# A change to a kernel

A Trainium2 kernel in Tile for eight cores. Each change is traced through the code before it is run; then its result is given, and at the end why.

## The inputs

From the reference program:

~~~python
kernel_name = 'mk_flamingo_gated_d1_seqx_r4_59e8da'
~~~

The reference program's inputs, by name, type and shape, before any split over the cores:

~~~text
x: bfloat16 [4, 512, 512]
fside_BxS2xS2_0: bfloat16 [4, 512, 512]
ctx_1024: bfloat16 [4, 512, 256]
g_xattn: bfloat16 [1]
g_ffn: bfloat16 [1]
L0_ffn_gate_w: bfloat16 [16, 512]
L0_ffn_w_gate: bfloat16 [16, 512, 352]
L0_ffn_w_up: bfloat16 [16, 512, 352]
L0_ffn_w_down: bfloat16 [16, 352, 512]
L0_ffn_ws_gate: bfloat16 [512, 704]
L0_ffn_ws_up: bfloat16 [512, 704]
L0_ffn_ws_down: bfloat16 [704, 512]
~~~

## The kernel

This version passes the check below. Parts that the changes do not touch are left out, as marked.

~~~python
import concourse.bass as bass
from concourse import mybir
from concourse.libnrt import ArmIdentity, get_dma_mask_from_physical
F32 = mybir.dt.float32
BF = mybir.dt.bfloat16
F16 = mybir.dt.float16
I32 = mybir.dt.int32
U32 = mybir.dt.uint32
ALU = mybir.AluOpType
AF = mybir.ActivationFunctionType
AX = mybir.AxisListType
E = mybir.EngineType
GROUPS = [list(range(8))]
CORES = ("core_a", "core_b", "hbm")
PAIRS = ("core_a", "core_b")
EPS = 1e-6
LN_EPS = 1e-5
MAGIC = 1536.0
BIG = 2048.0
ROWS = 2304
MCH = [(0, 128), (128, 128), (256, 96)]
SCH = [(0, 128), (128, 128), (256, 128), (384, 128), (512, 128), (640, 64)]
def input_shard_spec():
    return {
        "x": (PAIRS, "hbm", None),
        "fside_BxS2xS2_0": (PAIRS, None, None),
        "ctx_1024": (PAIRS, None, None),
        "L0_ffn_w_gate": (CORES, None, None),
        "L0_ffn_w_up": (CORES, None, None),
        "L0_ffn_w_down": (CORES, None, None),
    }
def kernel(tc, ins, outs):
    nc = tc.nc
    V, S, G, T = nc.vector, nc.scalar, nc.gpsimd, nc.tensor
    x_in, w_in, dw_in = ins["x"], ins["fside_BxS2xS2_0"], ins["ctx_1024"]
    out = outs[0]
    phys = {ArmIdentity(k, n=128).logical: k for k in range(128)}
    def after(ins_, *events):
        for e in events:
            tc.add_manual_dep(
                ins_.ins, e.ins.name,
                mybir.DependencyInfo(mybir.DependencyClass.Sync, mybir.DependencyReason.DATA),
                reason="load order",
            )
        return ins_
    with (
        tc.sbuf_pool(name="const", bufs=1) as cp,
        tc.sbuf_pool(name="wts", bufs=1) as wp,
        tc.sbuf_pool(name="work", bufs=1) as sp,
        tc.sbuf_pool(name="rot", bufs=2) as rp,
        tc.psum_pool(name="ps", bufs=7) as pp,
        tc.psum_pool(name="fin", bufs=1) as fp,
        tc.manual_schedule(engines={E.PE, E.Activation, E.DVE, E.Pool, E.SP}),
    ):
        def st(shape, dt=F32, name=None, pool=None, **k):
            return (pool or sp).tile(shape, dt, name=name, **k)
        def ps(shape, dt=F32):
            return pp.tile(shape, dt, name="ps", tag="ps")
        def fl(t):
            return t[:].rearrange("p a b -> p (a b)")
        pid = nc.partition_id()
        x_sb = st([128, 2, 512], BF, "x_sb", wp)
        for j in range(2):
            nc.sync.dma_start(out=x_sb[:, j], in_=x_in[0, j * 128:(j + 1) * 128])
        w_sb = st([128, 4, 512], BF, "w_sb", wp)
        for c in range(2):
            nc.sync.dma_start(out=w_sb[:, 2 * c:2 * c + 2], in_=w_in[0, 256 * c:256 * c + 256].rearrange("(c p) d -> p c d", p=128))
        dw_sb = st([128, 4, 256], BF, "dw_sb", wp)
        nc.sync.dma_start(out=dw_sb[:], in_=dw_in[0].rearrange("(c p) i -> p c i", p=128))
        gw_sb = st([16, 512], BF, "gw_sb", wp)
        nc.sync.dma_start(out=gw_sb[:], in_=ins["L0_ffn_gate_w"][:, :])
        gx_sb = st([128, 2], BF, "gx_sb", wp)
        nc.sync.dma_start(out=gx_sb[:, 0:1], in_=ins["g_xattn"][:].rearrange("(o k) -> o k", o=1).broadcast_to([128, 1]))
        nc.sync.dma_start(out=gx_sb[:, 1:2], in_=ins["g_ffn"][:].rearrange("(o k) -> o k", o=1).broadcast_to([128, 1]))
        xg = nc.dram_tensor("xg", [2560, 528], BF)
        yp = nc.dram_tensor("yp", [ROWS, 512], BF)
        e255d = nc.dram_tensor("e255d", [16, 512], BF)
        amx_all = st([128, 8, 8], F32, "amx_all")
        ama_all = st([128, 8, 4], F32, "ama_all")
        m_all = st([128, 8, 32], F16, "m_all")
        parts = [st([128, 8, 256], BF, f"parts{q}") for q in range(4)]
        fin_all = [st([128, 8, 256], BF, f"fin_all{q}") for q in range(4)]
        zero = st([128, 1056], BF, "zero", cp)
        V.memset(zero[:, 0:512], 0.0)
        lneps = st([128, 1], F32, "lneps", cp)
        V.memset(lneps[:], LN_EPS)
        warm = st([128, 1], F32, "warm", cp)
        def table(f):
            S.activation(warm[:], lneps[:], f)
        table(AF.Sqrt)
        iota_i = st([128, 128], I32, "iota_i", cp)
        G.iota(iota_i[:], pattern=[[1, 128]], base=0, channel_multiplier=0)
        col_i = st([128, 1], I32, "col_i", cp)
        G.iota(col_i[:], pattern=[[0, 1]], base=0, channel_multiplier=1)
        iota_f = st([128, 128], F32, "iota_f", cp)
        V.tensor_copy(iota_f[:], iota_i[:])
        col = st([128, 1], F32, "col", cp)
        V.tensor_copy(col[:], col_i[:])
        id32 = st([128, 128], F32, "id32", cp)
        V.tensor_scalar(out=id32[:], in0=iota_f[:], scalar1=col[:], scalar2=None, op0=ALU.is_equal)
        idb = st([128, 128], BF, "idb", cp)
        V.tensor_copy(idb[:], id32[:])
        id16 = st([128, 128], F16, "id16", cp)
        S.copy(id16[:], id32[:])
        hot = fp.tile([128, 512], F32, name="hot")
        def heat(n, cols=512):
            for _ in range(n):
                T.matmul(hot[:, 0:cols], zero[:, 0:128], zero[:, 0:cols], start=True, stop=True)
        heat(6)
        cc_ctx = tc.collective(
            replica_groups=GROUPS, sems=15,
            shared_outs=[amx_all[:], ama_all[:], xg[:, :], m_all[:], e255d[:, :]]
            + [t[:] for t in parts] + [t[:] for t in fin_all],
        )
        with cc_ctx as cc:
            sems = cc.sems
            def send(i, dst, src, **kind):
                return cc.remote_dma_broadcast_einops(dst, src, remote_sem=sems[i], **kind)
            def bcast(i, dst, src, **kind):
                inc = send(i, dst, src, **kind)
                return cc.wait_inc(sems[i], inc, acquire=[dst])
            def stats(src, j, mv):
                b6 = rp.tile([128, 6], F32, name="b6")
                V.bn_stats(out=b6[:], in_=src)
                V.bn_aggr(out=mv[:, j], in_=b6[:])
            def rowbc(colt, n, b=None, lo=0):
                b = b or ps([128, n, 128])
                for c in range(n):
                    T.transpose(b[:, lo + c], colt[:, lo + c:lo + c + 1].broadcast_to([128, 128]), id32[:])
                return b
            utri = st([128, 128], F16, "utri", cp)
            G.tensor_scalar(out=utri[:], in0=iota_f[:], scalar1=col[:], scalar2=None, op0=ALU.is_gt)
            ones = st([128, 128], F16, "ones", cp)
            G.memset(ones[:], 1.0)
            nbig = st([128, 128], F16, "nbig", cp)
            G.tensor_scalar(out=nbig[:], in0=id32[:], scalar1=-BIG, scalar2=None, op0=ALU.mult)
            ut32 = st([32, 32], F16, "ut32", cp)
            G.tensor_copy(ut32[:], utri[0:32, 0:32])
            G.memset(ut32[0:16, 16:32], 0.0)
            vi = st([128, 16], I32, "vi", cp)
            G.iota(vi[:].rearrange("p (r j) -> p r j", j=2), pattern=[[128, 8], [1280, 2]], base=-1024, channel_multiplier=1)
            vc = st([128, 16], F32, "vc", cp)
            G.tensor_copy(vc[:], vi[:])
            di = st([128, 2], I32, "di", cp)
            G.iota(di[:], pattern=[[128, 2]], base=0, channel_multiplier=1)
            dump = st([128, 2], F32, "dump", cp)
            G.tensor_copy(dump[:], di[:])
            prevm = st([128, 64], F16, "prevm", cp)
            G.memset(prevm[:], 0.0)
            for r in range(1, 8):
                G.memset(prevm[:, r * 8:r * 8 + r], 1.0)
            iotaL = st([128, 128, 16], F16, "iotaL", cp)
            def iota_part(i):
                G.tensor_scalar(out=iotaL[:, 32 * i:32 * i + 32], in0=iota_i[:, 32 * i:32 * i + 32].unsqueeze(2).broadcast_to([128, 32, 16]), scalar1=-BIG, scalar2=None, op0=ALU.add)
            iota_part(0)
            iota_part(1)
            mv = st([128, 2, 2], F32, "mv")
            sd = st([128, 2], F32, "sd")
            rs = st([128, 2], F32, "rs")
            xn = st([128, 2, 512], F32, "xn")
            ax = st([128, 2, 512], F32, "ax")
            aw = st([128, 4, 512], BF, "aw")
            amx = st([128, 2, 4], F32, "amx")
            for j in range(2):
# ... lines 165 to 167 left out
            for j in range(2):
                V.reciprocal(rs[:, j:j + 1], sd[:, j:j + 1])
                V.tensor_scalar(out=xn[:, j], in0=x_sb[:, j], scalar1=mv[:, j, 0:1], scalar2=rs[:, j:j + 1], op0=ALU.subtract, op1=ALU.mult)
                p = ps([128, 4, 128])
                for c in range(4):
                    T.transpose(p[:, c], xn[:, j, c * 128:(c + 1) * 128], id32[:])
                pT.append(p)
            heat(4)
            for c in range(2):
                S.activation(aw[:, 2 * c:2 * c + 2], w_sb[:, 2 * c:2 * c + 2], AF.Abs)
            ta = st([128, 2, 512], BF, "ta")
            V.tensor_tensor(out=ta[:, 0], in0=aw[:, 0], in1=aw[:, 1], op=ALU.max)
            V.tensor_reduce(out=amx[:, 0], in_=pT[0][:], axis=AX.X, op=ALU.max, apply_absolute_value=True)
            V.tensor_reduce(out=amx[:, 1], in_=pT[1][:], axis=AX.X, op=ALU.max, apply_absolute_value=True)
            got1 = bcast(0, amx_all[:], fl(amx), repeat="R p f -> S p R f")
            G.memset(zero[:, 512:1056], 0.0)
            iota_part(2)
            for j in range(2):
                S.activation(ax[:, j], xn[:, j], AF.Abs)
            adw = st([128, 4, 256], BF, "adw")
            S.activation(adw[:], dw_sb[:], AF.Abs)
            t1w = st([128, 512], BF, "t1w")
            V.tensor_tensor(out=ta[:, 1], in0=aw[:, 2], in1=aw[:, 3], op=ALU.max)
            V.tensor_tensor(out=t1w[:], in0=ta[:, 0], in1=ta[:, 1], op=ALU.max)
            def colmax_t(t, n):
                p = ps([128, n, 128], BF)
                for c in range(n):
                    T.transpose(p[:, c], t[:, c * 128:(c + 1) * 128], idb[:])
                return p
            def colmax(p, n, name):
                m = st([128, n], F32, name + "m")
                V.tensor_reduce(out=m[:], in_=p[:], axis=AX.X, op=ALU.max)
                m1 = st([128, n], F32, name + "m1")
                V.tensor_scalar(out=m1[:], in0=m[:], scalar1=EPS, scalar2=None, op0=ALU.max)
                r = st([128, n], F32, name + "r")
                V.reciprocal(r[:], m1[:])
                return r
            gwc = st([16, 512], F32, "gwc", cp)
            gsum = st([16, 1], F32, "gsum", cp)
            gmean = st([16, 1], F32, "gmean", cp)
            gwT = st([128, 4, 16], F32, "gwT", cp)
            cp_ = colmax_t(t1w, 4)
            gjunk = st([16, 512], BF, "gjunk", cp)
            S.activation(gjunk[:], gw_sb[:], AF.Copy, accum_out=gsum[:])
            wr = colmax(cp_, 4, "cw")
            heat(6)
            wsg = st([128, 4, 704], BF, "wsg", wp)
            after(nc.sync.dma_start(out=wsg[:], in_=ins["L0_ffn_ws_gate"].rearrange("(c p) i -> p c i", p=128)), got1)
            wsu = st([128, 4, 704], BF, "wsu", wp)
            nc.sync.dma_start(out=wsu[:], in_=ins["L0_ffn_ws_up"].rearrange("(c p) i -> p c i", p=128))
            wg, wu, wd = [], [], []
            for k in range(2):
                a = st([128, 4, 352], BF, f"wg{k}", wp)
                nc.sync.dma_start(out=a[:], in_=ins["L0_ffn_w_gate"][k].rearrange("(c p) i -> p c i", p=128))
                b = st([128, 4, 352], BF, f"wu{k}", wp)
                nc.sync.dma_start(out=b[:], in_=ins["L0_ffn_w_up"][k].rearrange("(c p) i -> p c i", p=128))
                c = st([128, 3, 512], BF, f"wd{k}", wp)
                nc.sync.dma_start(out=c[:, 0:2], in_=ins["L0_ffn_w_down"][k, 0:256].rearrange("(c p) h -> p c h", p=128))
                nc.sync.dma_start(out=c[0:96, 2], in_=ins["L0_ffn_w_down"][k, 256:352])
                wg.append(a); wu.append(b); wd.append(c)
            wsd = st([128, 6, 512], BF, "wsd", wp)
            nc.sync.dma_start(out=wsd[:, 0:5], in_=ins["L0_ffn_ws_down"][0:640].rearrange("(c p) h -> p c h", p=128))
            nc.sync.dma_start(out=wsd[0:64, 5], in_=ins["L0_ffn_ws_down"][640:704])
            def smooth(al, n, wr, name):
                pm = st([128, n], F32, name + "pm")
                V.tensor_reduce(out=pm[:], in_=al[:, bass.ds((pid // 2) * 2, 2)].rearrange("p r (j c) -> p c r j", c=n), axis=AX.XY, op=ALU.max)
                q = st([128, n], F32, name + "q")
                V.scalar_tensor_tensor(out=q[:], in0=pm[:], scalar=EPS, in1=wr[:], op0=ALU.max, op1=ALU.mult)
                s = st([128, n], F32, name + "s")
                S.activation(s[:], q[:], AF.Sqrt)
                s2 = st([128, n], F32, name + "s2")
                V.tensor_scalar(out=s2[:], in0=s[:], scalar1=EPS, scalar2=None, op0=ALU.max)
                r = st([128, n], F32, name + "r")
                V.reciprocal(r[:], s2[:])
                return s2, r
            s1, r1 = smooth(amx_all, 4, wr, "sm1")
            sb = rowbc(s1, 4)
            sb2 = rowbc(s1, 4)
            rb = rowbc(r1, 4)
            heat(6)
            sbS = st([128, 512], F32, "sbS")
            rbS = st([128, 512], F32, "rbS")
            def scales(rm, sc, inv):
                V.tensor_scalar(out=sc, in0=rm, scalar1=EPS, scalar2=1.0 / 127.0, op0=ALU.max, op1=ALU.mult)
                V.reciprocal(inv, sc)
            def rowmax(mag, row, acc, n):
                junk = rp.tile([128, n], BF, name=f"junk{n}")
                V.tensor_tensor_reduce(out=junk[:], in0=mag, in1=row, scale=1.0, scalar=0.0, op0=ALU.mult, op1=ALU.max, accum_out=acc)
            def quant(src, inv, nk, eng=None):
                q = rp.tile([128, nk * 128], F16, name=f"q{nk}{eng is V}")
                if eng is V:
                    V.tensor_scalar(out=q[:], in0=src, scalar1=inv, scalar2=MAGIC, op0=ALU.mult, op1=ALU.add)
                else:
                    S.activation(q[:], src, AF.Copy, scale=inv, bias=MAGIC)
                p = ps([128, nk, 128], F16)
                for k in range(nk):
                    T.transpose(p[:, k], q[:, k * 128:(k + 1) * 128], id16[:])
                return p
            def evac(eng, dst, p):
                if eng is S:
                    S.activation(dst, p[:], AF.Copy, bias=-MAGIC)
                else:
                    V.tensor_scalar(out=dst, in0=p[:], scalar1=-MAGIC, scalar2=None, op0=ALU.add)
            ws = st([128, 4, 512], F32, "ws")
            xs = st([128, 2, 512], F32, "xs")
            wm = st([128, 4], F32, "wm")
            xm = st([128, 2], F32, "xm")
            wsc = st([128, 4], F32, "wsc")
            winv = st([128, 4], F32, "winv")
            xsc = st([128, 2], F32, "xsc")
            xinv = st([128, 2], F32, "xinv")
            wqT = st([128, 4, 512], BF, "wqT")
            xqT = st([128, 4, 256], BF, "xqT")
            wscb_p = None
            V.tensor_tensor(out=ws[:, 0], in0=w_sb[:, 0], in1=fl(sb), op=ALU.mult)
            S.copy(sbS[:], fl(sb2))
            S.copy(rbS[:], fl(rb))
            for c in (3, 2):
                G.tensor_tensor(out=ws[:, c], in0=w_sb[:, c], in1=sbS[:], op=ALU.mult)
            for j in range(2):
                G.tensor_tensor(out=xs[:, j], in0=xn[:, j], in1=rbS[:], op=ALU.mult)
            iota_part(3)
            G.tensor_scalar(out=gmean[:], in0=gsum[:], scalar1=1.0 / 512.0, scalar2=None, op0=ALU.mult)
            G.tensor_scalar(out=gwc[:], in0=gw_sb[:], scalar1=gmean[:], scalar2=None, op0=ALU.subtract)
            def w_mul(c):
                V.tensor_tensor(out=ws[:, c], in0=w_sb[:, c], in1=fl(sb), op=ALU.mult)
            def w_max(c):
                rowmax(aw[:, c], fl(sb), wm[:, c:c + 1], 512)
            def x_max(j):
                rowmax(ax[:, j], fl(rb), xm[:, j:j + 1], 512)
            def sc_(rm, sc):
                V.tensor_scalar(out=sc, in0=rm, scalar1=EPS, scalar2=1.0 / 127.0, op0=ALU.max, op1=ALU.mult)
            w1_ = lambda t, c: t[:, c:c + 1]
            wq = lambda c: wqT[:, :, c * 128:(c + 1) * 128]
            xq = lambda j: xqT[:, :, j * 128:(j + 1) * 128]
            w_max(0); w_mul(1)
            sc_(w1_(wm, 0), w1_(wsc, 0))
            w_max(1)
            V.reciprocal(w1_(winv, 0), w1_(wsc, 0))
            p0 = quant(ws[:, 0], w1_(winv, 0), 4)
            heat(1)
            w_max(3)
            sc_(w1_(wm, 1), w1_(wsc, 1))
            w_max(2)
            V.reciprocal(w1_(winv, 1), w1_(wsc, 1))
            p1 = quant(ws[:, 1], w1_(winv, 1), 4)
            heat(1)
            sc_(wm[:, 2:4], wsc[:, 2:4])
            x_max(0)
            V.reciprocal(winv[:, 2:4], wsc[:, 2:4])
            p3 = quant(ws[:, 3], w1_(winv, 3), 4)
            heat(1)
            evac(V, wq(0), p0)
            sc_(w1_(xm, 0), w1_(xsc, 0))
            p2 = quant(ws[:, 2], w1_(winv, 2), 4)
            heat(1)
            x_max(1)
            V.reciprocal(w1_(xinv, 0), w1_(xsc, 0))
            px0 = quant(xs[:, 0], w1_(xinv, 0), 4)
            heat(1)
            sc_(w1_(xm, 1), w1_(xsc, 1))
            evac(V, wq(1), p1)
            V.reciprocal(w1_(xinv, 1), w1_(xsc, 1))
            px1 = quant(xs[:, 1], w1_(xinv, 1), 4)
            evac(V, wq(3), p3)
            wscb_p = rowbc(wsc, 4)
            evac(S, wq(2), p2)
            table(AF.Silu)
            evac(V, xq(0), px0)
            evac(V, xq(1), px1)
            d2 = st([128, 2, 256], BF, "d2")
            V.tensor_tensor(out=d2[:], in0=adw[:, 0:2], in1=adw[:, 2:4], op=ALU.max)
            d1 = st([128, 256], BF, "d1")
            V.tensor_tensor(out=d1[:], in0=d2[:, 0], in1=d2[:, 1], op=ALU.max)
            wscb = st([128, 512], F32, "wscb")
            S.copy(wscb[:], fl(wscb_p))
            tg = st([128, 2], F32, "tg", cp)
            S.activation(tg[:], gx_sb[:], AF.Tanh)
            a = st([128, 2, 256], F32, "a")
            aa = st([128, 2, 256], F32, "aa")
            ama = st([128, 2, 2], F32, "ama")
            hp = []
            for j in range(2):
                h = ps([128, 512])
                for k in range(4):
                    T.matmul(h[:], xqT[:, k, j * 128:(j + 1) * 128], wqT[:, k], start=(k == 0), stop=(k == 3))
                hp.append(h)
            dcp = colmax_t(d1, 2)
            pg = ps([128, 4, 16])
            for c in range(4):
                T.transpose(pg[:, c], gwc[:, c * 128:(c + 1) * 128], id32[0:16, 0:16])
            heat(2)
            hs = [st([128, 512], F32, f"hs{j}") for j in range(2)]
            sg = [st([128, 256], F32, f"sg{j}") for j in range(2)]
            for j in range(2):
                for half in range(2):
                    cs = slice(256 * half, 256 * half + 256)
                    V.scalar_tensor_tensor(out=hs[j][:, cs], in0=hp[j][:, cs], scalar=xsc[:, j:j + 1], in1=wscb[:, cs], op0=ALU.mult, op1=ALU.mult)
                    if half == 0:
                        S.activation(sg[j][:], hs[j][:, 0:256], AF.Silu)
            pa = []
            for j in range(2):
                V.tensor_tensor(out=a[:, j], in0=sg[j][:], in1=hs[j][:, 256:512], op=ALU.mult)
                p = ps([128, 2, 128])
                for c in range(2):
                    T.transpose(p[:, c], a[:, j, c * 128:(c + 1) * 128], id32[:])
                pa.append(p)
            for j in range(2):
                V.tensor_reduce(out=ama[:, j], in_=pa[j][:], axis=AX.X, op=ALU.max, apply_absolute_value=True)
            got2 = bcast(1, ama_all[:], fl(ama), repeat="R p f -> S p R f")
            table(AF.Sqrt)
            S.copy(gwT[:], pg[:])
            dr = colmax(dcp, 2, "cd")
            heat(6)
            for j in range(2):
                S.activation(aa[:, j], a[:, j], AF.Abs)
            after(nc.sync.dma_start(out=xg[1024:1280].rearrange("(p j) d -> p (j d)", j=2), in_=zero[:]), got2)
            nc.sync.dma_start(out=yp[:, :].rearrange("(q p j) d -> p q (j d)", p=128, j=2), in_=zero[:, 0:1024].unsqueeze(1).broadcast_to([128, 9, 1024]))
            s3, r3 = smooth(ama_all, 2, dr, "sm2")
            sdb = rowbc(s3, 2)
            rdb = rowbc(r3, 2)
            sdb2 = rowbc(s3, 2)
            heat(4)
            sdS = st([128, 256], F32, "sdS")
            rdS = st([128, 256], F32, "rdS")
            ds_ = ws[:, 0:2].rearrange("p a (b c) -> p (a b) c", b=2)
            as_ = st([128, 2, 256], F32, "as_")
            dm = st([128, 4], F32, "dm")
            am = st([128, 2], F32, "am")
            dsc = st([128, 4], F32, "dsc")
            dinv = st([128, 4], F32, "dinv")
# ... lines 399 to 402 left out
            aqT = st([128, 2, 256], BF, "aqT")
            V.tensor_tensor(out=ds_[:, 0:2], in0=dw_sb[:, 0:2], in1=fl(sdb).unsqueeze(1).broadcast_to([128, 2, 256]), op=ALU.mult)
            S.copy(rdS[:], fl(rdb))
            S.copy(sdS[:], fl(sdb2))
            G.tensor_tensor(out=as_[:], in0=a[:], in1=rdS[:].unsqueeze(1).broadcast_to([128, 2, 256]), op=ALU.mult)
            for c in (2, 3):
                G.tensor_tensor(out=ds_[:, c], in0=dw_sb[:, c], in1=sdS[:], op=ALU.mult)
            dq = lambda c: dqT[:, :, c * 128:(c + 1) * 128]
            def d_max(c):
                rowmax(adw[:, c], fl(sdb), w1_(dm, c), 256)
            def a_max(j):
                rowmax(aa[:, j], fl(rdb), w1_(am, j), 256)
            d_max(0)
            d_max(1)
            a_max(0)
            sc_(dm[:, 0:2], dsc[:, 0:2])
            a_max(1)
            V.reciprocal(dinv[:, 0:2], dsc[:, 0:2])
            pd = []
            for c in range(2):
                pd.append(quant(ds_[:, c], w1_(dinv, c), 2))
                heat(1)
            d_max(2)
            V.tensor_scalar(out=dst[:, 0:2], in0=dsc[:, 0:2], scalar1=tg[:, 0:1], scalar2=None, op0=ALU.mult)
            sc_(am[:], asc[:])
            d_max(3)
            V.reciprocal(ainv[:], asc[:])
            sc_(dm[:, 2:4], dsc[:, 2:4])
            evac(V, dq(0), pd[0])
            V.reciprocal(dinv[:, 2:4], dsc[:, 2:4])
            V.tensor_scalar(out=dst[:, 2:4], in0=dsc[:, 2:4], scalar1=tg[:, 0:1], scalar2=None, op0=ALU.mult)
            dscb_p = rowbc(dst, 2)
            pq = [quant(as_[:, j], w1_(ainv, j), 2, V) for j in range(2)]
            evac(V, dq(1), pd[1])
            dscb = st([128, 512], F32, "dscb")
            for c in range(2, 4):
                pd.append(quant(ds_[:, c], w1_(dinv, c), 2))
            dscb_q = ps([128, 2, 128])
            for c in range(2):
                T.transpose(dscb_q[:, c], dst[:, 2 + c:3 + c].broadcast_to([128, 128]), id32[:])
            for j in range(2):
                evac(V, aqT[:, :, j * 128:(j + 1) * 128], pq[j])
            evac(S, dq(2), pd[2])
            evac(V, dq(3), pd[3])
            S.copy(dscb[:, 0:256], fl(dscb_p))
            S.copy(dscb[:, 256:512], fl(dscb_q))
            x1 = st([128, 2, 512], F32, "x1")
            x1T = xs[:].rearrange("p j (c q) -> p j c q", c=4)
            m8 = st([128, 2, 8], F32, "m8")
            i8 = st([128, 2, 8], U32, "i8")
# ... lines 453 to 461 left out
            for j in range(2):
                y = ps([128, 512])
                for k in range(2):
                    T.matmul(y[:], aqT[:, k, j * 128:(j + 1) * 128], dqT[:, k], start=(k == 0), stop=(k == 1))
                yp_.append(y)
            for j in range(2):
                V.scalar_tensor_tensor(out=t1[:, j], in0=yp_[j][:], scalar=asc[:, j:j + 1], in1=dscb[:], op0=ALU.mult, op1=ALU.mult)
            G.tensor_tensor(out=x1[:, 1], in0=t1[:, 1], in1=x_sb[:, 1], op=ALU.add)
            V.tensor_tensor(out=x1[:, 0], in0=t1[:, 0], in1=x_sb[:, 0], op=ALU.add)
            heat(2)
            lg = ps([128, 2, 16])
            hiT = st([128, 4, 256], BF, "hiT")
            o12 = st([128, 2, 2, 16], F32, "o12")
# ... lines 475 to 477 left out
            def gather_x(j):
                return send(3, xg[1280 * j:1280 * j + 1024, 0:512].rearrange("(r p) d -> r p d", r=8), xb[:, j], repeat="R p f -> S R p f", local_sem=sems[14])
            px = []
            for j in range(2):
                p = ps([128, 4, 128])
                for c in range(4):
                    T.transpose(p[:, c], x1[:, j, c * 128:(c + 1) * 128], id32[:])
                px.append(p)
                heat(1)
            S.copy(x1T[:, 0, 0:2], px[0][:, 0:2])
            stats(x1[:, 0], 0, mv2)
            S.activation(sd2[:, 0:1], mv2[:, 0, 1:2], AF.Sqrt, bias=lneps[:])
            S.copy(x1T[:, 0, 2:4], px[0][:, 2:4])
            V.reciprocal(rs2[:, 0:1], sd2[:, 0:1])
            V.tensor_scalar(out=xb[:, 0], in0=x1[:, 0], scalar1=mv2[:, 0, 0:1], scalar2=rs2[:, 0:1], op0=ALU.subtract, op1=ALU.mult)
            inc = gather_x(0)
            stats(x1[:, 1], 1, mv2)
            S.copy(x1T[:, 1], px[1][:])
            S.activation(sd2[:, 1:2], mv2[:, 1, 1:2], AF.Sqrt, bias=lneps[:])
            V.reciprocal(rs2[:, 1:2], sd2[:, 1:2])
            table(AF.Exp)
            V.tensor_scalar(out=nrs[:], in0=rs2[:], scalar1=-1.0, scalar2=None, op0=ALU.mult)
            V.tensor_tensor(out=nm2[:], in0=mv2[:, :, 0], in1=nrs[:], op=ALU.mult)
            S.activation(xb[:, 1], x1[:, 1], AF.Identity, bias=nm2[:, 1:2], scale=rs2[:, 1:2])
            for j in range(2):
                for c in range(4):
                    T.matmul(lg[:, j], x1T[:, j, c], gwT[:, c], start=(c == 0), stop=(c == 3))
            heat(2)
            for j in range(2):
# ... lines 507 to 521 left out
            for j in range(2):
                ex = rp.tile([128, 16], F32, name="ex")
# ... lines 524 to 531 left out
            def up_mm(wt, xT, o, n):
                p = ps([128, 256])
                for k in range(4):
                    T.matmul(p[0:n], wt[:, k, o:o + n], xT[:, k], start=(k == 0), stop=(k == 3))
                return p
            def up_act(dst, pgt, put, n):
                gs = rp.tile([128, 256], F32, name="gs")
                S.activation(gs[0:n], pgt[0:n], AF.Silu)
                V.tensor_tensor(out=dst, in0=gs[0:n], in1=put[0:n], op=ALU.mult)
            def up_piece(wt_g, wt_u, xT, dst, o, n):
                up_act(dst, up_mm(wt_g, xT, o, n), up_mm(wt_u, xT, o, n), n)
            def shared(m):
                o, n = SCH[m]
                up_piece(wsg, wsu, hiT, aS[0:n, m], o, n)
# ... lines 546 to 570 left out
            R = st([128, 2, 16, 2], F16, "R")
            G.tensor_tensor(out=R[:, :, :, 1], in0=vc[:].unsqueeze(1).broadcast_to([128, 2, 16]), in1=ge[:], op=ALU.mult)
            G.tensor_tensor(out=R[:, :, :, 0], in0=vc[:].unsqueeze(1).broadcast_to([128, 2, 16]), in1=R[:, :, :, 1], op=ALU.subtract)
            L = st([128, 2, 128, 16], F16, "L")
# ... lines 575 to 577 left out
            xe = st([128, 2, 2, 528], BF, "xe")
            cc.wait_inc(sems[3], inc, acquire=[xg[:, :]])
            pi = [ps([128, 32, 2]) for k in range(2)]
            def slots(k, i):
                V.tensor_tensor(out=L[:, k, :, i:i + 8], in0=iotaL[:, :, i:i + 8], in1=lo[:, k, i:i + 8].unsqueeze(1).broadcast_to([128, 128, 8]), op=ALU.is_equal)
            def gather(k):
                for i in range(16):
                    T.matmul(pi[k][:], L[:, k, :, i], R[:, k, i].unsqueeze(1).broadcast_to([128, 32, 2]), start=(i == 0), stop=(i == 15))
                V.tensor_scalar(out=idx[:, k], in0=pi[k][:, 0], scalar1=1024.0, scalar2=None, op0=ALU.add)
                for hh in range(2):
                    G.indirect_dma_start(out=xe[:, k, hh], out_offset=None, in_=xg[:, :],
                                         in_offset=bass.IndirectOffsetOnAxis(ap=idx[:, k, hh:hh + 1], axis=0))
# ... lines 590 to 604 left out
            def turn(k, hh, eng):
                p = ps([128, 4, 128], BF)
                for c in range(4):
                    T.transpose(p[:, c], xe[:, k, hh, c * 128:(c + 1) * 128], idb[:])
                if eng is S:
                    S.copy(xeT[:, k, :, hh * 128:(hh + 1) * 128], p[:])
                else:
                    V.tensor_copy(xeT[:, k, :, hh * 128:(hh + 1) * 128], p[:])
            def slot_w(k):
                V.tensor_copy(wsl[:, k], xe[:, k, :, bass.ds(pid * 2 + 512 + k, 1)].bitcast(F16))
            def gate_up(k, m):
                o, n = MCH[m]
                up_piece(wg[k], wu[k], xeT[:, k], aE[0:n, k, m], o, n)
            def down_e(k, hh):
                p = ps([128, 512])
                for m, (o, n) in enumerate(MCH):
                    T.matmul(p[:], aE[0:n, k, m, hh * 128:(hh + 1) * 128], wd[k][0:n, m], start=(m == 0), stop=(m == 2))
                if hh:
                    S.activation(eo[:, k, 1], p[:], AF.Copy, scale=wsl[:, k, 1:2])
                else:
                    V.tensor_scalar(out=eo[:, k, 0], in0=p[:], scalar1=wsl[:, k, 0:1], scalar2=None, op0=ALU.mult)
                return p
            def scatter(k):
                prev = None
                for hh in (1, 0):
                    sc = G.indirect_dma_start(out=yp[:, :], out_offset=bass.IndirectOffsetOnAxis(ap=row[:, k, hh:hh + 1], axis=0),
                                              in_=eo[:, k, hh], in_offset=None, **({"compute_op": ALU.add} if k == 1 else {}))
                    if prev is not None:
                        tc.declare_no_dep(sc.ins, prev.ins, reason="rows of one expert are distinct")
                    prev = sc
            def half_mm(p, wt, o, n, hh):
                t = slice(hh * 128, hh * 128 + 128)
                for k in range(4):
                    T.matmul(p[0:n, t], wt[:, k, o:o + n], xeT[:, 0, k, t], start=(k == 0), stop=(k == 3))
# ... lines 639 to 694 left out
            def exchange(q):
                j, h = quarters[q]
                return send(6 + q, parts[q][:], yp[1280 * j:1280 * j + 1024, 256 * h:256 * h + 256], rearrange="R (S p) f -> S p R f", local_sem=sems[14])
            inc6 = [exchange(q) for q in range(3)] + [None]
            cc.wait_inc(sems[5], inc5, acquire=[e255d[:, :]])
            e255s = st([16, 512], BF, "e255s")
            nc.sync.dma_start(out=e255s[:], in_=e255d[:, :])
            fin = [ps([128, 256]) for q in range(4)]
            def down(q):
                j, h = quarters[q]
                cs = slice(256 * h, 256 * h + 256)
                for m, (o, n) in enumerate(SCH):
                    T.matmul(fin[q][:], aS[0:n, m, j * 128:(j + 1) * 128], wsd[0:n, m, cs], start=(m == 0), stop=False)
            def late(q):
                j, h = quarters[q]
                T.matmul(fin[q][:], wvT[:, j], e255s[:, 256 * h:256 * h + 256], start=False, stop=False)
# ... lines 711 to 719 left out
            def combine(q):
                j, h = quarters[q]
                cc.wait_inc(sems[6 + q], inc6[q], acquire=[parts[q][:]])
                for r in range(8):
                    T.matmul(fin[q][:], idb[:], parts[q][:, r], start=False, stop=(r == 7))
                V.scalar_tensor_tensor(out=fin_all[q][:, 0], in0=fin[q][:], scalar=tg[:, 1:2], in1=x1[:, j, 256 * h:256 * h + 256], op0=ALU.mult, op1=ALU.add)
            def deliver(qs, then=None):
                for arm in tc.SwitchCoreId([E.Pool, E.SP], n=128):
# ... lines 728 to 732 left out
                    for q in qs:
# ... lines 734 to 737 left out
                        else:
                            tot = sum(bin(get_dma_mask_from_physical(ArmIdentity(phys[base + i], n=128).pa.phys, arm.pa.phys)).count("1") for i in range(1, 8))
                            cc.wait_inc(sems[10 + q], tot, acquire=[fin_all[q][:]])
                            nc.sync.dma_start(out=out[:].rearrange("b (r j p) d -> j p (b r) d", r=2, j=2)[j, :, :, 256 * h:256 * h + 256], in_=fin_all[q][:])
                    if then is not None and me:
# ... lines 743 to 750 left out
            deliver([1, 2, 3])
            cc.wait_inc(sems[14], 6 * G.remote_dma_broadcast_local_sem_inc, acquire_for_writing=[yp[:, :], xb[:]], block_collective=True)
~~~

## The check

Each version is built for the chip and then run in the instruction-level simulator with its race detector on. The run must end, and the outputs must be finite and agree with the reference within bounds. A version can fail by a data race, a semaphore race, a deadlock, NaN or inf, wrong values, a read of memory that it has not written, or a refusal by the build. The simulator fills memory that was never written with NaN and refuses most reads of bytes that still belong to an earlier tile. Tile gives a tile its slot at its first write; tiles of one tag take their slots in the order in which the code first writes them, while other ready work may be reordered; a deadlock over slots is found when the kernel is built.

## Change 1, to the kernel above

~~~diff
--- before.py
+++ after.py
@@ -59,6 +59,7 @@
         def fl(t):
             return t[:].rearrange("p a b -> p (a b)")
         pid = nc.partition_id()
+        par = pid % 2
         x_sb = st([128, 2, 512], BF, "x_sb", wp)
         for j in range(2):
             nc.sync.dma_start(out=x_sb[:, j], in_=x_in[0, j * 128:(j + 1) * 128])
@@ -66,7 +67,9 @@
         for c in range(2):
             nc.sync.dma_start(out=w_sb[:, 2 * c:2 * c + 2], in_=w_in[0, 256 * c:256 * c + 256].rearrange("(c p) d -> p c d", p=128))
         dw_sb = st([128, 4, 256], BF, "dw_sb", wp)
-        nc.sync.dma_start(out=dw_sb[:], in_=dw_in[0].rearrange("(c p) i -> p c i", p=128))
+        for o in range(2):
+            at = par * 128 if o == 0 else ((pid + 1) % 2) * 128
+            nc.sync.dma_start(out=dw_sb[:, :, o * 128:o * 128 + 128], in_=dw_in[0].rearrange("(c p) i -> p c i", p=128)[:, :, bass.ds(at, 128)])
         gw_sb = st([16, 512], BF, "gw_sb", wp)
         nc.sync.dma_start(out=gw_sb[:], in_=ins["L0_ffn_gate_w"][:, :])
         gx_sb = st([128, 2], BF, "gx_sb", wp)
@@ -76,7 +79,8 @@
         yp = nc.dram_tensor("yp", [ROWS, 512], BF)
         e255d = nc.dram_tensor("e255d", [16, 512], BF)
         amx_all = st([128, 8, 8], F32, "amx_all")
-        ama_all = st([128, 8, 4], F32, "ama_all")
+        ama_all = st([128, 8, 3], F32, "ama_all")
+        wq = st([128, 2, 514], F32, "wq")
         m_all = st([128, 8, 32], F16, "m_all")
         parts = [st([128, 8, 256], BF, f"parts{q}") for q in range(4)]
         fin_all = [st([128, 8, 256], BF, f"fin_all{q}") for q in range(4)]
@@ -109,7 +113,7 @@
         heat(6)
         cc_ctx = tc.collective(
             replica_groups=GROUPS, sems=15,
-            shared_outs=[amx_all[:], ama_all[:], xg[:, :], m_all[:], e255d[:, :]]
+            shared_outs=[amx_all[:], ama_all[:], wq[:], xg[:, :], m_all[:], e255d[:, :]]
             + [t[:] for t in parts] + [t[:] for t in fin_all],
         )
         with cc_ctx as cc:
@@ -212,26 +216,28 @@
             wr = colmax(cp_, 4, "cw")
             heat(6)
             wsg = st([128, 4, 704], BF, "wsg", wp)
-            after(nc.sync.dma_start(out=wsg[:], in_=ins["L0_ffn_ws_gate"].rearrange("(c p) i -> p c i", p=128)), got1)
+            nc.sync.dma_start(out=wsg[:], in_=ins["L0_ffn_ws_gate"].rearrange("(c p) i -> p c i", p=128))
             wsu = st([128, 4, 704], BF, "wsu", wp)
-            nc.sync.dma_start(out=wsu[:], in_=ins["L0_ffn_ws_up"].rearrange("(c p) i -> p c i", p=128))
+            after(nc.sync.dma_start(out=wsu[:], in_=ins["L0_ffn_ws_up"].rearrange("(c p) i -> p c i", p=128)), got1)
             wg, wu, wd = [], [], []
-            for k in range(2):
+            def load_expert(k, got=None):
                 a = st([128, 4, 352], BF, f"wg{k}", wp)
-                nc.sync.dma_start(out=a[:], in_=ins["L0_ffn_w_gate"][k].rearrange("(c p) i -> p c i", p=128))
+                ld = nc.sync.dma_start(out=a[:], in_=ins["L0_ffn_w_gate"][k].rearrange("(c p) i -> p c i", p=128))
+                if got is not None:
+                    after(ld, got)
                 b = st([128, 4, 352], BF, f"wu{k}", wp)
                 nc.sync.dma_start(out=b[:], in_=ins["L0_ffn_w_up"][k].rearrange("(c p) i -> p c i", p=128))
                 c = st([128, 3, 512], BF, f"wd{k}", wp)
                 nc.sync.dma_start(out=c[:, 0:2], in_=ins["L0_ffn_w_down"][k, 0:256].rearrange("(c p) h -> p c h", p=128))
                 nc.sync.dma_start(out=c[0:96, 2], in_=ins["L0_ffn_w_down"][k, 256:352])
                 wg.append(a); wu.append(b); wd.append(c)
-            wsd = st([128, 6, 512], BF, "wsd", wp)
-            nc.sync.dma_start(out=wsd[:, 0:5], in_=ins["L0_ffn_ws_down"][0:640].rearrange("(c p) h -> p c h", p=128))
-            nc.sync.dma_start(out=wsd[0:64, 5], in_=ins["L0_ffn_ws_down"][640:704])
-            def smooth(al, n, wr, name):
+            load_expert(0)
+            def smooth(mx, own_mx, n, wr, name):
                 pm = st([128, n], F32, name + "pm")
-                V.tensor_reduce(out=pm[:], in_=al[:, bass.ds((pid // 2) * 2, 2)].rearrange("p r (j c) -> p c r j", c=n), axis=AX.XY, op=ALU.max)
+                V.tensor_reduce(out=pm[:], in_=mx, axis=AX.XY, op=ALU.max)
                 q = st([128, n], F32, name + "q")
+                if own_mx is not None:
+                    V.tensor_tensor(out=pm[:], in0=pm[:], in1=own_mx, op=ALU.max)
                 V.scalar_tensor_tensor(out=q[:], in0=pm[:], scalar=EPS, in1=wr[:], op0=ALU.max, op1=ALU.mult)
                 s = st([128, n], F32, name + "s")
                 S.activation(s[:], q[:], AF.Sqrt)
@@ -240,7 +246,7 @@
                 r = st([128, n], F32, name + "r")
                 V.reciprocal(r[:], s2[:])
                 return s2, r
-            s1, r1 = smooth(amx_all, 4, wr, "sm1")
+            s1, r1 = smooth(amx_all[:, bass.ds((pid // 2) * 2, 2)].rearrange("p r (j c) -> p c r j", c=4), None, 4, wr, "sm1")
             sb = rowbc(s1, 4)
             sb2 = rowbc(s1, 4)
             rb = rowbc(r1, 4)
@@ -268,122 +274,121 @@
                     S.activation(dst, p[:], AF.Copy, bias=-MAGIC)
                 else:
                     V.tensor_scalar(out=dst, in0=p[:], scalar1=-MAGIC, scalar2=None, op0=ALU.add)
-            ws = st([128, 4, 512], F32, "ws")
+            ws = st([128, 2, 512], F32, "ws")
             xs = st([128, 2, 512], F32, "xs")
-            wm = st([128, 4], F32, "wm")
+            wm = st([128, 2], F32, "wm")
             xm = st([128, 2], F32, "xm")
-            wsc = st([128, 4], F32, "wsc")
-            winv = st([128, 4], F32, "winv")
+            winv = st([128, 2], F32, "winv")
             xsc = st([128, 2], F32, "xsc")
             xinv = st([128, 2], F32, "xinv")
-            wqT = st([128, 4, 512], BF, "wqT")
             xqT = st([128, 4, 256], BF, "xqT")
-            wscb_p = None
-            V.tensor_tensor(out=ws[:, 0], in0=w_sb[:, 0], in1=fl(sb), op=ALU.mult)
+            scales_of = lambda o: wq[:, o, 512:514]
+            ints_of = lambda o: wq[:, o, 0:512].bitcast(BF).rearrange("p (k e) -> p k e", k=4)
+            wsc = scales_of(0)
+            w1_ = lambda t, c: t[:, c:c + 1]
+            wqs = lambda i: ints_of(0)[:, :, i * 128:(i + 1) * 128]
+            xq = lambda j: xqT[:, :, j * 128:(j + 1) * 128]
+            def mine(t, i):
+                return t[:, bass.ds(par + 2 * i, 1)].rearrange("p o d -> p (o d)")
+            def w_max(i):
+                rowmax(mine(aw, i), fl(sb), w1_(wm, i), 512)
+            def x_max(j):
+                rowmax(ax[:, j], fl(rb), w1_(xm, j), 512)
+            def sc_(rm, sc):
+                V.tensor_scalar(out=sc, in0=rm, scalar1=EPS, scalar2=1.0 / 127.0, op0=ALU.max, op1=ALU.mult)
             S.copy(sbS[:], fl(sb2))
             S.copy(rbS[:], fl(rb))
-            for c in (3, 2):
-                G.tensor_tensor(out=ws[:, c], in0=w_sb[:, c], in1=sbS[:], op=ALU.mult)
-            for j in range(2):
-                G.tensor_tensor(out=xs[:, j], in0=xn[:, j], in1=rbS[:], op=ALU.mult)
-            iota_part(3)
-            G.tensor_scalar(out=gmean[:], in0=gsum[:], scalar1=1.0 / 512.0, scalar2=None, op0=ALU.mult)
-            G.tensor_scalar(out=gwc[:], in0=gw_sb[:], scalar1=gmean[:], scalar2=None, op0=ALU.subtract)
-            def w_mul(c):
-                V.tensor_tensor(out=ws[:, c], in0=w_sb[:, c], in1=fl(sb), op=ALU.mult)
-            def w_max(c):
-                rowmax(aw[:, c], fl(sb), wm[:, c:c + 1], 512)
-            def x_max(j):
-                rowmax(ax[:, j], fl(rb), xm[:, j:j + 1], 512)
-            def sc_(rm, sc):
-                V.tensor_scalar(out=sc, in0=rm, scalar1=EPS, scalar2=1.0 / 127.0, op0=ALU.max, op1=ALU.mult)
-            w1_ = lambda t, c: t[:, c:c + 1]
-            wq = lambda c: wqT[:, :, c * 128:(c + 1) * 128]
-            xq = lambda j: xqT[:, :, j * 128:(j + 1) * 128]
-            w_max(0); w_mul(1)
+            G.tensor_tensor(out=ws[:, 1], in0=mine(w_sb, 1), in1=sbS[:], op=ALU.mult)
+            G.tensor_tensor(out=xs[:, 0], in0=xn[:, 0], in1=rbS[:], op=ALU.mult)
+            w_max(0)
+            V.tensor_tensor(out=ws[:, 0], in0=mine(w_sb, 0), in1=fl(sb), op=ALU.mult)
             sc_(w1_(wm, 0), w1_(wsc, 0))
             w_max(1)
             V.reciprocal(w1_(winv, 0), w1_(wsc, 0))
+            sc_(w1_(wm, 1), w1_(wsc, 1))
+            x_max(0)
+            V.reciprocal(w1_(winv, 1), w1_(wsc, 1))
+            sc_(w1_(xm, 0), w1_(xsc, 0))
             p0 = quant(ws[:, 0], w1_(winv, 0), 4)
             heat(1)
-            w_max(3)
-            sc_(w1_(wm, 1), w1_(wsc, 1))
-            w_max(2)
-            V.reciprocal(w1_(winv, 1), w1_(wsc, 1))
             p1 = quant(ws[:, 1], w1_(winv, 1), 4)
-            heat(1)
-            sc_(wm[:, 2:4], wsc[:, 2:4])
-            x_max(0)
-            V.reciprocal(winv[:, 2:4], wsc[:, 2:4])
-            p3 = quant(ws[:, 3], w1_(winv, 3), 4)
-            heat(1)
-            evac(V, wq(0), p0)
-            sc_(w1_(xm, 0), w1_(xsc, 0))
-            p2 = quant(ws[:, 2], w1_(winv, 2), 4)
-            heat(1)
+            wscb_p = rowbc(wsc, 2)
+            evac(V, wqs(0), p0)
+            V.reciprocal(w1_(xinv, 0), w1_(xsc, 0))
             x_max(1)
-            V.reciprocal(w1_(xinv, 0), w1_(xsc, 0))
+            evac(V, wqs(1), p1)
+            for arm in tc.SwitchCoreId([E.Pool], n=128):
+                me = arm.logical % 8
+                to = ArmIdentity(phys[arm.logical - me + (me ^ 1)], n=128).pa
+                mask = get_dma_mask_from_physical(arm.pa.phys, to.phys)
+                back = get_dma_mask_from_physical(to.phys, arm.pa.phys)
+                cc.remote_dma(wq[:, 1], wq[:, 0], remote_sem=sems[4], pid=to.pnc, routing_id=to.rid, dma_engine_mask=mask)
+                gotp = cc.wait_inc(sems[4], bin(back).count("1"), acquire=[wq[:, 1]])
+            sc_(w1_(xm, 1), w1_(xsc, 1))
+            V.tensor_tensor(out=xs[:, 1], in0=xn[:, 1], in1=rbS[:], op=ALU.mult)
+            V.reciprocal(w1_(xinv, 1), w1_(xsc, 1))
+            wscb = st([128, 2, 256], F32, "wscb")
+            S.copy(wscb[:, 0], fl(wscb_p))
             px0 = quant(xs[:, 0], w1_(xinv, 0), 4)
             heat(1)
-            sc_(w1_(xm, 1), w1_(xsc, 1))
-            evac(V, wq(1), p1)
-            V.reciprocal(w1_(xinv, 1), w1_(xsc, 1))
             px1 = quant(xs[:, 1], w1_(xinv, 1), 4)
-            evac(V, wq(3), p3)
-            wscb_p = rowbc(wsc, 4)
-            evac(S, wq(2), p2)
             table(AF.Silu)
+            tg = st([128, 2], F32, "tg", cp)
+            S.activation(tg[:], gx_sb[:], AF.Tanh)
             evac(V, xq(0), px0)
             evac(V, xq(1), px1)
             d2 = st([128, 2, 256], BF, "d2")
             V.tensor_tensor(out=d2[:], in0=adw[:, 0:2], in1=adw[:, 2:4], op=ALU.max)
             d1 = st([128, 256], BF, "d1")
             V.tensor_tensor(out=d1[:], in0=d2[:, 0], in1=d2[:, 1], op=ALU.max)
-            wscb = st([128, 512], F32, "wscb")
-            S.copy(wscb[:], fl(wscb_p))
-            tg = st([128, 2], F32, "tg", cp)
-            S.activation(tg[:], gx_sb[:], AF.Tanh)
+            iota_part(3)
+            G.tensor_scalar(out=gmean[:], in0=gsum[:], scalar1=1.0 / 512.0, scalar2=None, op0=ALU.mult)
+            G.tensor_scalar(out=gwc[:], in0=gw_sb[:], scalar1=gmean[:], scalar2=None, op0=ALU.subtract)
             a = st([128, 2, 256], F32, "a")
             aa = st([128, 2, 256], F32, "aa")
-            ama = st([128, 2, 2], F32, "ama")
-            hp = []
-            for j in range(2):
-                h = ps([128, 512])
-                for k in range(4):
-                    T.matmul(h[:], xqT[:, k, j * 128:(j + 1) * 128], wqT[:, k], start=(k == 0), stop=(k == 3))
-                hp.append(h)
+            ama = st([128, 3], F32, "ama")
+            hs = st([128, 2, 2, 256], F32, "hs")
+            sg = st([128, 2, 128], F32, "sg")
+            def hidden(o):
+                h = ps([128, 2, 256])
+                for j in range(2):
+                    for k in range(4):
+                        T.matmul(h[:, j], xqT[:, k, j * 128:(j + 1) * 128], ints_of(o)[:, k], start=(k == 0), stop=(k == 3))
+                for j in range(2):
+                    V.scalar_tensor_tensor(out=hs[:, o, j], in0=h[:, j], scalar=xsc[:, j:j + 1], in1=wscb[:, o], op0=ALU.mult, op1=ALU.mult)
+                    S.activation(sg[:, j], hs[:, o, j, 0:128], AF.Silu)
+                p = ps([128, 2, 128])
+                for j in range(2):
+                    V.tensor_tensor(out=a[:, j, o * 128:(o + 1) * 128], in0=sg[:, j], in1=hs[:, o, j, 128:256], op=ALU.mult)
+                    T.transpose(p[:, j], a[:, j, o * 128:(o + 1) * 128], id32[:])
+                V.tensor_reduce(out=ama[:, o:o + 1], in_=fl(p), axis=AX.X, op=ALU.max, apply_absolute_value=True)
+            hidden(0)
+            V.tensor_copy(ama[:, 2:3], ama[:, 0:1])
             dcp = colmax_t(d1, 2)
             pg = ps([128, 4, 16])
             for c in range(4):
                 T.transpose(pg[:, c], gwc[:, c * 128:(c + 1) * 128], id32[0:16, 0:16])
             heat(2)
-            hs = [st([128, 512], F32, f"hs{j}") for j in range(2)]
-            sg = [st([128, 256], F32, f"sg{j}") for j in range(2)]
-            for j in range(2):
-                for half in range(2):
-                    cs = slice(256 * half, 256 * half + 256)
-                    V.scalar_tensor_tensor(out=hs[j][:, cs], in0=hp[j][:, cs], scalar=xsc[:, j:j + 1], in1=wscb[:, cs], op0=ALU.mult, op1=ALU.mult)
-                    if half == 0:
-                        S.activation(sg[j][:], hs[j][:, 0:256], AF.Silu)
-            pa = []
-            for j in range(2):
-                V.tensor_tensor(out=a[:, j], in0=sg[j][:], in1=hs[j][:, 256:512], op=ALU.mult)
-                p = ps([128, 2, 128])
-                for c in range(2):
-                    T.transpose(p[:, c], a[:, j, c * 128:(c + 1) * 128], id32[:])
-                pa.append(p)
-            for j in range(2):
-                V.tensor_reduce(out=ama[:, j], in_=pa[j][:], axis=AX.X, op=ALU.max, apply_absolute_value=True)
-            got2 = bcast(1, ama_all[:], fl(ama), repeat="R p f -> S p R f")
+            S.copy(gwT[:], pg[:])
+            wscb_o = ps([128, 2, 128])
+            for c in range(2):
+                T.transpose(wscb_o[:, c], scales_of(1)[:, c:c + 1].broadcast_to([128, 128]), id32[:])
+            S.copy(wscb[:, 1], fl(wscb_o))
+            hidden(1)
+            got2 = bcast(1, ama_all[:], ama[:], repeat="R p f -> S p R f")
             table(AF.Sqrt)
-            S.copy(gwT[:], pg[:])
             dr = colmax(dcp, 2, "cd")
             heat(6)
             for j in range(2):
                 S.activation(aa[:, j], a[:, j], AF.Abs)
+            load_expert(1, gotp)
             after(nc.sync.dma_start(out=xg[1024:1280].rearrange("(p j) d -> p (j d)", j=2), in_=zero[:]), got2)
+            wsd = st([128, 6, 512], BF, "wsd", wp)
+            nc.sync.dma_start(out=wsd[:, 0:5], in_=ins["L0_ffn_ws_down"][0:640].rearrange("(c p) h -> p c h", p=128))
+            nc.sync.dma_start(out=wsd[0:64, 5], in_=ins["L0_ffn_ws_down"][640:704])
             nc.sync.dma_start(out=yp[:, :].rearrange("(q p j) d -> p q (j d)", p=128, j=2), in_=zero[:, 0:1024].unsqueeze(1).broadcast_to([128, 9, 1024]))
-            s3, r3 = smooth(ama_all, 2, dr, "sm2")
+            pair = (pid // 2) * 2 + (pid + 1) % 2
+            s3, r3 = smooth(ama_all[:, bass.ds(pair, 1), 1:3].rearrange("p (o r) c -> p c o r", o=1), ama[:, 0:2], 2, dr, "sm2")
             sdb = rowbc(s3, 2)
             rdb = rowbc(r3, 2)
             sdb2 = rowbc(s3, 2)
~~~

### Trace

1. The diff, hunk by hunk.
 - `par = pid % 2`.
 - The `dw_sb` load becomes two column-block loads at a runtime offset.
 - `ama_all` shrinks to [128,8,3]. A new shared tile `wq` [128,2,514] F32 is added.
 - `shared_outs` gains `wq[:]`.
 - `got1` moves from the `wsg` load to `wsu`. `load_expert` wraps the expert loads, and `wsd` moves later.
 - `smooth` takes a prepared view and an optional own maximum.
 - Quantization covers two of the four weight chunks. The pair exchanges `wq` on `sems[4]`. `hidden(o)` runs per half. `ws`, `wm` and `winv` halve; `wqT`, `hp` and `pa` go.
 - `ama` becomes [128,3], and `smooth` for sm2 reads the partner's row.

2. Which channels sit where? `mine(t, i)` selects chunk `par + 2 * i`. On an even core that is chunks 0 and 2, on an odd core 1 and 3. The old code put gate in columns 0:256 and up in 256:512, so chunk `par` is a gate half and `par + 2` the matching up half. The scaled product uses `hs[:, o, j, 0:128]` for Silu and `128:256` as multiplier, so the halves pair correctly. Block `o=0` of `a` holds channels `par*128..`, and `o=1` the others.

3. Does `dw_sb` follow that order? For `o=0`, `at = par * 128`; for `o=1`, `((pid + 1) % 2) * 128`. On core 0 the offsets are 0 and 128; on core 5 they are 128 and 0. Both blocks of 128 columns are written, so all 256 are covered in local order. `adw`, `d1`, `dcp`, `dr` and `ds_` inherit it. The second projection contracts over that index, so one permutation on both operands leaves the product unchanged.

4. Do the maxima for sm2 match? Column 0 of `ama` is own, 1 is other, 2 a copy of own (`V.tensor_copy(ama[:, 2:3], ama[:, 0:1])`). A partner's columns 1:3 are therefore (its other, its own), which locally is (own, other). `pair` for core 4 is 4+1 = 5, for core 5 it is 4+0 = 4. The view `"p (o r) c -> p c o r"` is [128,2,1,1], reduced over XY to [128,2], then maxed with `ama[:, 0:2]`. All three columns are written before `bcast(1, ...)`. The order agrees.

5. Are the peer's integers usable? The weight shard uses `(PAIRS, None, None)`, while `x` also splits by `hbm`. The old `smooth` already reduced `amx_all` over rows `(pid // 2) * 2` and the next, so both cores derive the same `s1` for the same weights. Quantized rows and scales therefore depend only on the weight row, and the partner's result is the one that would have been computed locally.

6. Bytes of `wq`. `wq[:, o, 0:512].bitcast(BF)` is 1024 bf16 = 4×256. `wqs(0)` covers e 0..127 and `wqs(1)` e 128..255 for every k. `scales_of(0)` is columns 512:514, written by the two `sc_` calls. So 514 words are all written on V before the send, with no NaN in the block. Both evacuations read fp16 PSUM and write bf16 in SBUF, which is legal for VectorE.

7. The exchange: `cc.remote_dma(wq[:, 1], wq[:, 0], remote_sem=sems[4], ...)` goes to `me ^ 1`, and the wait is `bin(back).count("1")` with `back` the mask from peer to self. `deliver` prints the same formula, `get_dma_mask_from_physical(source, arm)`, for its own wait. Is `sems[4]` shared? Printed uses are 0, 1, 3, 5, 6+q, 10+q and 14. The five earlier shared targets outside parts and fin need five numbers from 0..5, which leaves one free. The line for `m_all` is left out; nothing printed shows a second use of 4.

8. Can an arriving write clash locally? `wq[:, 1]` has no local writer, and its readers, the `scales_of(1)` transposes and `ints_of(1)` matmuls, follow a wait that names it in `acquire`. `wq[:, 0]` is never written again after the send, so a late source read is harmless.

9. Does Pool hang? Before the exchange it runs `ws[:, 1]` and `xs[:, 0]`, whose inputs are `sbS` and `rbS` from ScalarE. The send needs only work that precedes it. The wait needs the peer's send, which never depends on the peer's own wait. `iota_part(3)`, `gmean` and `gwc` now come behind that wait; the `pg` transposes need `gwc`, but nothing before either send needs `pg`. No cycle. `xs[:, 1]` moved to V, after `rbS`, so it is written before `px1`.

10. PSUM slots, seven of tag `ps`. Order: pT0, pT1, cp_, sb, sb2, rb, p0, p1, wscb_p, px0, px1, h, p, dcp, pg, wscb_o, h, p. At px0 the possible live set is rb, p0, p1, wscb_p, and rb dies at `x_max(1)`, which V issues without needing px0. `sb` ends at the `ws[:, 0]` product and `w_max(1)`, before p0 is needed. At the second `h`, live tiles are dcp, pg, wscb_o; pg is copied by ScalarE before wscb_o. No build deadlock.

11. `h = ps([128, 2, 256])` is 2 KiB, one bank with two groups. Group j=0 runs its four matmuls to `stop` before j=1 starts. The Trainium skill's PSUM page says `first_mm` clears the bits of the bank but not data, so finished j=0 sums survive. V reads afterwards under tracked dependencies, so PE writing and V reading one bank are ordered.

12. Operand legality. `mine(w_sb, 1)` with `sbS` on Pool is SBUF only, keeping the skill's rule that GpSimd cannot touch PSUM. `rowmax(mine(aw, i), fl(sb), ...)` has one PSUM input. Runtime `ds` slices on V already exist in `slot_w`; `par + 2 * i` tops out at 3, inside four chunks. `bass.ds(pair, 1)` stays within 0..7.

13. `gotp` keeps the wait of the last arm of `SwitchCoreId`, and `load_expert(1, gotp)` makes an SP load depend on it. Only one arm runs on a core; would the edge name an instruction never executed? The acquired tile's readers outside the switch need edges out of the arms too, so dependencies leaving the switch must be carried. How the manual edge is carried is not printed. The load has no data hazard, so if carried at all the values stand. This remains the main build or hang risk.

14. Space and loads: `wqT` (4096 B) and half of `ws` go, `wq` adds 4112 B, so SBUF use falls. `wsd` and expert 1 are loaded before their readers; the moved `got1` orders only loads. `dscb_p`, `as_` and `ds_` keep their shapes (`ws[:, 0:2]` is now all of `ws`).

15. Weighing: indices, maxima, slots and wait counts close. The riskiest new access is the PE read of `wq[:, 1]`, closed by `gotp = cc.wait_inc(sems[4], ..., acquire=[wq[:, 1]])`. Residual risk lies in the edge from an arm's wait (hang or refusal) and in the unseen use of `sems[2]` or `sems[4]`. The forecast is a pass.

Verdict before the run: it passes the check (chance of passing: 70 in 100).

### Result

The version passed the check.

## Why change 1 passed

A near version produced NaN or inf:

~~~text
concourse.bass_interp.WorkerFailure: Worker process crashed during simulation: 1 (exit code 1), 4 (exit code 1), 6 (exit code 1), 8 (exit code 1)
Worker 1 raised bass_rust.NonfiniteError: wq_137 has 1 nan elements, 0.0007599708171206226%
(The other workers' errors are in this exception's `raised`, and on stderr.)
~~~

From that version to this one:

~~~diff
--- before.py
+++ after.py
@@ -81,5 +81,5 @@
         amx_all = st([128, 8, 8], F32, "amx_all")
         ama_all = st([128, 8, 3], F32, "ama_all")
-        wq = st([128, 2, 1028], BF, "wq")
+        wq = st([128, 2, 514], F32, "wq")
         m_all = st([128, 8, 32], F16, "m_all")
         parts = [st([128, 8, 256], BF, f"parts{q}") for q in range(4)]
@@ -283,6 +283,6 @@
             xinv = st([128, 2], F32, "xinv")
             xqT = st([128, 4, 256], BF, "xqT")
-            scales_of = lambda o: wq[:, o, 1024:1028].bitcast(F32)
-            ints_of = lambda o: wq[:, o, 0:1024].rearrange("p (k e) -> p k e", k=4)
+            scales_of = lambda o: wq[:, o, 512:514]
+            ints_of = lambda o: wq[:, o, 0:512].bitcast(BF).rearrange("p (k e) -> p k e", k=4)
             wsc = scales_of(0)
             w1_ = lambda t, c: t[:, c:c + 1]
~~~

The easiest place to break is the block that carries two kinds of data to the partner: bf16 integers and fp32 scales in one tile, sent by `cc.remote_dma(wq[:, 1], wq[:, 0], ...)`.

The near version declared it `wq = st([128, 2, 1028], BF, "wq")` and put the scales in through `.bitcast(F32)`. The low half of an fp32 scale is arbitrary mantissa bits. Read as bf16, 254 of its 65536 patterns are NaN.

One half of `wq` has 128 × 1028 = 131584 bf16 elements, and 1/131584 is the message's 0.00076%. With 256 scales per half, about one such pattern is expected. The message names `wq_137` but no instruction; the check is likely made at the transfer.

The passing line `wq = st([128, 2, 514], F32, "wq")` reverses the view. The scales are then real fp32 numbers. Two packed integers form a word whose upper half is a bf16 integer of magnitude near 127 or less, so its exponent is never all ones.

The message's element count and the repair together give the deciding rule: finiteness is judged in the dtype of the view through which the bytes are read, and the transfer reads `wq[:, 0]` without a bitcast, so in the tile's declared dtype. The bytes were sound in both versions. No chip run is shown.

The arrival holds because `cc.wait_inc(sems[4], ..., acquire=[wq[:, 1]])` makes this core's later reads of that half wait. Those reads come after the switch, where a reader waits for the largest count that any arm announces, and the join pads the other arms up to it.

The trace in hindsight. The forecast was right. Step 6 came nearest, but its "514 words are all written", leading to "no NaN in the block", does not suffice: every element of the near version was written too. What decides is the F32 view, which it did not test.

One sentence of step 9 is false: "`iota_part(3)`, `gmean` and `gwc` now come behind that wait". `cc.wait_inc` by default executes nothing and holds no engine, so Pool is not held there.

Step 7 rested on left-out lines for the use of `sems[2]` and `sems[4]`, step 13 on a guess about how the edge from an arm is carried. The pass shows that neither does harm in the simulator; it does not show how the manual edge is carried. Step 13's worry about an instruction that is never executed misreads the wait, which only declares a count in whichever arm it stands.

To carry over. When one shared tile carries fp32 values and packed bf16 integers between cores, check that every element is finite in the dtype of each view through which an instruction or a DMA reads it, not only that every byte is written.
